# A change to a kernel

A Trainium2 kernel in raw Bass. Each change is traced through the code before it is run; then its result is given, and at the end why.

## The inputs

From the reference program:

~~~python
kernel_name = 'mk_xattn_ffn_d1_seqx_r4_4fec20'
~~~

The reference program's inputs, by name, type and shape:

~~~text
x: float32 [2, 1024, 256]
ctx_1024: float32 [2, 64, 256]
mask_BxS2_bk0: bool [2, 64]
L0_xattn_ln_x_w: float32 [256]
L0_xattn_ln_x_b: float32 [256]
L0_xattn_ln_l_w: float32 [256]
L0_xattn_ln_l_b: float32 [256]
L0_xattn_Wq: float32 [256, 512]
L0_xattn_Wkv: float32 [256, 1024]
L0_xattn_q_scale: float32 [64]
L0_xattn_k_scale: float32 [64]
L0_xattn_Wo: float32 [512, 256]
L0_xattn_ln_o_w: float32 [256]
L0_xattn_ln_o_b: float32 [256]
L0_ffn_router_w: float32 [256, 16]
L0_ffn_expert_bias: float32 [16]
L0_ffn_shared_w1: float32 [1, 256, 1024]
L0_ffn_shared_w2: float32 [1, 256, 1024]
L0_ffn_shared_w3: float32 [1, 1024, 256]
L0_ffn_routed_w1: float32 [16, 256, 256]
L0_ffn_routed_w2: float32 [16, 256, 256]
L0_ffn_routed_w3: float32 [16, 256, 256]
~~~

## The kernel

This version passes the check below. Parts that the changes do not touch are left out, as marked.

~~~python
from contextlib import ExitStack
import concourse.bass as bass
from concourse import mybir
F32 = mybir.dt.float32
F32R = mybir.dt.float32r
I32 = mybir.dt.int32
ACT = mybir.ActivationFunctionType
ALU = mybir.AluOpType
AX = mybir.AxisListType
B, S, D = 2, 1024, 256
M = 64
H, DH = 8, 64
INNER = H * DH
P = 128
DK = D // P
TQ = S // P
TK = TQ + 1
NT = B * TQ
BH = B * H
QC = 512
CH = S // QC
SCALE = 8.0
LN_EPS, L2_EPS = 1e-5, 1e-12
MASKED = -1e30
E, HID = 16, 256
SH = 1024
SU = SH // P
GR = 512
RCOL = 32
RT = P // RCOL
RR = TQ // RT
NG = NT * P // GR
TOP = 2
NS = (TOP * NT * P + E * (P - 1)) // P
NGAT = 3
FAR = 99.0
PAIRS = B * H // 2
NCH = PAIRS * CH
BATCH = 3
PHASES = TK // BATCH
RING = 3
SLOTS = CH * TK
PROBS = 2 * BATCH
TURNS = 5
LAST = 3
ADDS = TK - LAST
def wait(eng, sem, value):
    if isinstance(value, int) and value <= 0:
        return
    eng.wait_ge(sem, value)
def build(nc, x, ctx, mask, ln_x_w, ln_x_b, ln_l_w, ln_l_b, wq, wkv, q_scale, k_scale, wo,
          ln_o_w, ln_o_b, router_w, expert_bias, sw1, sw2, sw3, rw1, rw2, rw3, out, dbg=None):
    es = ExitStack()
    def sb(name, shape, dt=F32, stack=es):
        return stack.enter_context(nc.sbuf_tensor(name, shape, dt))
    def sem(name):
        return es.enter_context(nc.semaphore(name))
    xs_dram = nc.dram_tensor("slot_rows", (NS * P, D), F32, kind="Internal").ap()
    ys_dram = nc.dram_tensor("slot_results", (NS * P, D), F32, kind="Internal").ap()
    rec_dram = nc.dram_tensor("row_sum_reciprocals", (2, 2 * QC), F32, kind="Internal").ap()
# ... lines 61 to 70 left out
    wr = sb("wr", [P, DK, RCOL])
# ... lines 72 to 101 left out
    early.enter_context(nc.sbuf_tensor("rest_of_first", [P, (nc.sbuf_bytes_remaining - first_end) // 4], F32))
# ... lines 103 to 132 left out
    xfT = sb("xfT", [P, DK, NT * P], stack=ffn)
# ... lines 134 to 137 left out
    if nc.sbuf_bytes_remaining > att_end:
        ffn.enter_context(nc.sbuf_tensor("rest_of_att", [P, (nc.sbuf_bytes_remaining - att_end) // 4], F32))
    w12s = sb("w12s", [P, DK, 2, SH], stack=ffn)
    ffn.close()
    rt = ExitStack()
    W12_AT = 4 * (B * H * TQ * DH + 3 * NT * D)
    CST_AT = 4 * (TQ + 2 * TK) * B * INNER
    rt.enter_context(nc.sbuf_tensor("below_consts", [P, CST_AT // 4], F32))
# ... lines 146 to 151 left out
    onehot = [sb(f"onehot{k}", [P, NT, E], stack=rt) for k in range(TOP)]
    logits = sb("logits", [P, RR, B * P], stack=rt)
    score = sb("score", [P, NT, E], stack=rt)
    sel = sb("sel", [P, NT, E], stack=rt)
# ... lines 156 to 172 left out
    PER_E = 4 * DK * 2 * HID
    OVER_C = (CST_AT - W12_AT) // PER_E
    OVER_R = (CST_AT + cst_bytes - W12_AT) // PER_E
    OVER_END = -(-(CST_AT + rt_bytes - W12_AT) // PER_E)
    rt.close()
    early.close()
    bank = [es.enter_context(nc.psum_tensor(f"bank{i}", [P, 512], F32)) for i in range(8)]
# ... lines 180 to 194 left out
    xres_loaded = [sem(f"xres_loaded{i}") for i in range(2)]
    y_made, y_used, cvar_ready, crs_ready = sem("y_made"), sem("y_used"), sem("cvar_ready"), sem("crs_ready")
    xf_ready, xf_turned, xf_moved = sem("xf_ready"), sem("xf_turned"), sem("xf_moved")
    logits_made, logits_ready, logits_turned = sem("logits_made"), sem("logits_ready"), sem("logits_turned")
    d_consts, score_ready, taken_ready, counts_made, routed = (sem("d_consts"), sem("score_ready"),
                                                              sem("taken_ready"), sem("counts_made"), sem("routed"))
# ... lines 201 to 211 left out
    NC_CONST = 10
    def pair_loop(eng, body, n):
        body(0)
        with eng.Fori(1, n - 1) as t:
            body(t)
        body(n - 1)
    def inside(s):
        return not isinstance(s, int) or 0 <= s < NS
    def slot_loop(eng, body):
        for c in range(4):
            body(c, 0, c)
        with eng.Fori(1, NS // 4) as i:
            for c in range(4):
                body(4 * i + c, i, c)
        for s in range(NS // 4 * 4, NS + 1):
            body(s, s // 4, s % 4)
    ROUNDS = {1: (None, None, 0, 1), 2: (2, 3, 4, 5), 3: (6, 7, 8, 9), 4: (10, 11, 12, 13), 5: (14, 15, 16, None)}
    NROUND = CH * TQ + 1
    TURN_AT = {0: (0, 1), 1: (2, 3, 4)}
    K_LEFT, K_RIGHT, Q_LEFT, Q_RIGHT, K_CTX = range(TURNS)
    ring_at, ring_order = {}, []
    def ring_put(*key):
        ring_at[key] = len(ring_order)
        ring_order.append(key)
    def ring_rounds(i, numbers):
        for r in numbers:
            if r is not None:
                ring_put("piece", i, r, 0)
                ring_put("piece", i, r, 1)
    for g in range(TURNS):
        ring_put("turn", 0, g)
    ring_rounds(0, range(NROUND))
    for i in range(PAIRS):
        ring_put("neg", i)
        for f in range(CH * PHASES):
            if i + 1 < PAIRS:
                for g in TURN_AT.get(f, ()):
                    ring_put("turn", i + 1, g)
                ring_rounds(i + 1, ROUNDS.get(f, ()))
            if f == PHASES:
                ring_put("sum", 2 * i)
            if f == 0 and i:
                ring_put("sum", 2 * i - 1)
    ring_put("sum", NCH - 1)
    def ring_freed(n):
        return sum(key[0] != "sum" for key in ring_order[:n])
    def ring_kept(n):
        return sum(key[0] == "sum" for key in ring_order[:max(n, 0)])
    def ring_bank(u):
        return bank[4 + u % RING]
    O_BANK = 7
    LOW, HIGH = slice(0, DH), slice(DH, P)
    GB = NG - 1
    FIRST = 2
    EARLY = FIRST
    COUNT_AT = 15
    def beside(n):
        t = FIRST + n // 2
        return t if n >= 0 and n % 2 == 0 and t < TQ else None
    def cbanks(t, late=False):
        i = 4 if t == 0 else 2 if t == EARLY and not late else 6
        return bank[i], bank[i + 1]
    block = es.enter_context(nc.Block())
    @block.sync
    def _(sp):
        c = consts_loaded
        def load_x(t, kind):
            wait(sp, x_used, t)
            for b in range(B):
                if kind == "latent":
                    sp.dma_start(xin[:, b, :], x[b, bass.ds(t * P, P), :]).then_inc(x_loaded, 16)
                else:
                    for r in range(P // M):
                        sp.dma_start(xin[r * M:(r + 1) * M, b, :], ctx[b, :, :]).then_inc(x_loaded, 16)
        load_x(0, "latent")
        for k in range(DK):
            sp.dma_start(wqkv[:, k, 0:INNER], wq[k * P:(k + 1) * P, :]).then_inc(w_loaded, 16)
            sp.dma_start(wqkv[:, k, INNER:], wkv[k * P:(k + 1) * P, :]).then_inc(w_loaded, 16)
        for r in range(2):
            sp.dma_start(qks[r * DH:(r + 1) * DH, 0:1], q_scale.rearrange("(p a) -> p a", a=1)).then_inc(c, 16)
            sp.dma_start(qks[r * DH:(r + 1) * DH, 1:2], k_scale.rearrange("(p a) -> p a", a=1)).then_inc(c, 16)
        for b in range(B):
            sp.dma_start(mask_i[:, b:b + 1], mask[b, :].rearrange("(m a) -> m a", a=1)).then_inc(c, 16)
        for r in (0, DH):
            sp.dma_start(maskrow_i[r:r + 1, :, :], mask.rearrange("(a b) m -> a b m", a=1)).then_inc(c, 16)
        sp.dma_start(ebias[:, :], expert_bias.rearrange("(a d) -> a d", a=1).to_broadcast([P, E])).then_inc(c, 16)
        sp.dma_start(wr[:, :, 0:E], router_w.rearrange("(k p) e -> p k e", p=P)).then_inc(c, 16)
        with sp.Fori(1, TQ) as t:
            load_x(t, "latent")
        load_x(TQ, "context")
        sp.wait_ge(masks_made, 1)
        for s in range(NS):
            sp.dma_start(xs_dram[s * P:(s + 1) * P, :], zrow[:, :]).then_inc(xs_zeroed, 16)
        for w, src in enumerate((sw1, sw2)):
            sp.dma_start(w12s[:, :, w, :], src[0].rearrange("(k p) h -> p k h", p=P)).then_inc(w12s_loaded, 16)
        def spread_sums(m):
            sp.wait_ge(sum_kept, m + 1)
            wait(sp, rec_ready, m)
            for rows in (LOW, HIGH):
                sp.dma_start(spread[rows, :], rec[rows.start:rows.start + 1, m % 2, :]
                             .rearrange("a (p c) -> a p c", c=2 * QC // P)).then_inc(sum_spread, 16)
        def repeat_rec(m):
            sp.wait_ge(rec_ready, m + 1)
            sp.dma_start(rec_dram[m % 2, :].rearrange("(p c) -> p c", p=P), spread_rec[:, :]).then_inc(rec_stored, 16)
            sp.wait_ge(rec_stored, 16 * (m + 1))
            for h, rows in enumerate((LOW, HIGH)):
                sp.dma_start(rec[rows, m % 2, :], rec_dram[m % 2:m % 2 + 1, h * QC:(h + 1) * QC].to_broadcast([DH, QC]))\
                    .then_inc(rec_loaded, 16)
# ... lines 320 to 326 left out
        def load_res(t):
            wait(sp, xres_used, t - 1)
            for b in range(B):
                sp.dma_start(xres[:, t % 2, b, :], x[b, bass.ds(t * P, P), :]).then_inc(xres_loaded[t % 2], 16)
# ... lines 331 to 339 left out
        def load_w12(e):
            sp.dma_start(w12r[:, e, :, 0:HID], rw1[e].rearrange("(k p) h -> p k h", p=P)).then_inc(wr_loaded, 16)
            sp.dma_start(w12r[:, e, :, HID:], rw2[e].rearrange("(k p) h -> p k h", p=P)).then_inc(wr_loaded, 16)
# ... lines 343 to 356 left out
        def slot(s, i, c):
            if inside(s + 3):
                wait(sp, slot_turned, s)
                sp.dma_start(xsl[:, (c + 3) % 4, :], xs_dram[bass.ds((s + 3) * P, P), :])\
                    .then_inc(slot_loaded[(c + 3) % 4], 16)
            if inside(s - 1):
                sp.wait_ge(yo_ready, s)
                sp.dma_start(ys_dram[bass.ds((s - 1) * P, P), :], yo[:, (c + 1) % 2, :])\
                    .then_inc(yo_stored[(c + 1) % 2], 16)
# ... lines 366 to 375 left out
    def _(pool):
# ... lines 377 to 379 left out
        g.memset(ident[:, :], 0.0)
        g.memset(wr[:, :, E:], 0.0)
        g.drain()
        g.affine_select(out=ident[:, :], in_=ident[:, :], compare_op=ALU.not_equal, fill=1.0,
                        base=0, pattern=[[-1, P]], channel_multiplier=1)
        g.drain().then_inc(ident_made, 1)
        def deviations(made, count, ready):
            pool.wait_ge(made, count)
            g.tensor_tensor(sd[:, :, :], mv[:, :, 1:2], eps[:, :, :], ALU.add)
            g.drain()
            g.tensor_tensor(rs[:, :, :], sd[:, :, :], half[:, :, :], ALU.pow).then_inc(ready, 1)
# ... lines 391 to 399 left out
        def stage_a(t):
            deviations(var_ready, 2 * t + 3, rs_ready)
            if not (isinstance(t, int) and t == TQ - 1):
                deviations(var_ready, 2 * t + 4, rs_ready)
        stage_a(0)
# ... lines 405 to 448 left out
        def add_bias(t):
            pool.wait_ge(xres_loaded[t % 2], 32 * (t // 2 + 1))
            g.tensor_tensor(xres[:, t % 2, :, :], xres[:, t % 2, :, :], lno[:, 1, :].unsqueeze(1).to_broadcast([P, 2, D]),
                            ALU.add).then_inc(xres_ready, 1)
# ... lines 453 to 461 left out
        for n in range(NT):
            for k in range(TOP):
                g.indirect_dma_start(out=xs_dram, out_offset=bass.IndirectOffsetOnAxis(ap=posi[:, n, k:k + 1], axis=0),
                                     in_=xf[:, n, :], in_offset=None).then_inc(scattered, 16)
        for p in range(2):
            pool.wait_ge(yo_stored[p], 16 * ((NS + 1 - p) // 2))
# ... lines 468 to 474 left out
    def _(pe):
        mm_ = nc.tensor.matmul
        pe.wait_ge(ident_made, 1)
        def turn_x(t):
            pe.wait_ge(xnorm_ready, t + 1)
            for c in range(B):
                for k in range(DK):
                    last = nc.tensor.transpose(bank[c][:, k * P:(k + 1) * P], xn2[:, c, k * P:(k + 1) * P], ident[:, :])
                last.then_inc(xt_turned, 1)
        def project(n, c, j):
            made, used = ((q_made, q_used), (k_made, k_used), (v_made, v_used))[j]
            pe.wait_ge(xT_ready, n + 1)
            wait(pe, used, n - 1)
            for k in range(DK):
                last = mm_(bank[2 + 3 * c + j][:, :], xT[:, c, k, :], wqkv[:, k, j * INNER:(j + 1) * INNER],
                           start=(k == 0), stop=(k == DK - 1))
            last.then_inc(made, 1)
        turn_x(0)
        def stage_a(t):
            for j in range(3):
                project(2 * t, 0, j)
            for j in range(2):
                project(2 * t + 1, 1, j)
            turn_x(t + 1)
            project(2 * t + 1, 1, 2)
        pe.wait_ge(w_loaded, 16 * 2 * DK)
        pair_loop(pe, stage_a, TQ)
        for c in range(B):
# ... lines 503 to 508 left out
        def ring_slot(*key):
            u = ring_at[key]
            if u >= RING:
                wait(pe, ring_used, ring_freed(u + 1 - RING))
                wait(pe, sum_kept, ring_kept(u + 1 - RING))
            return ring_bank(u)
        def turn_heads(i, g):
            b, j = divmod(i, PAIRS // B)
            cols = slice(j * P, (j + 1) * P)
            src, first, n = {K_LEFT: (kn, 0, 4), K_RIGHT: (kn, 4, 4), K_CTX: (kn, TQ, 1),
                             Q_LEFT: (on, 0, 4), Q_RIGHT: (on, 4, 4)}[g]
            dst = ring_slot("turn", i, g)
            for a in range(n):
                last = nc.tensor.transpose(dst[:, a * P:(a + 1) * P], src[:, first + a, b, cols], ident[:, :])
            last.then_inc(ring_made, 1)
        def piece_round(i, r):
            p, b = i % 2, i // (PAIRS // B)
            two = [ring_slot("piece", i, r, h) for h in range(2)]
            if r < CH * TQ:
                t, c = divmod(r, CH)
                if r == 0:
                    pe.wait_ge(ring_used, ring_freed(ring_at[("turn", i, Q_LEFT)] + 1))
                if t == TQ // 2 and c == 0:
                    pe.wait_ge(ring_used, ring_freed(ring_at[("turn", i, Q_RIGHT)] + 1))
                for h, rows in enumerate((LOW, HIGH)):
                    mm_(two[h][:, :], q_hi[p][rows, t * P:(t + 1) * P], k_hi[p][rows, c * QC:(c + 1) * QC],
                        start=True, stop=True).then_inc(ring_made, 1)
            else:
                pe.wait_ge(ring_used, ring_freed(ring_at[("turn", i, K_CTX)] + 1))
                for h, rows in enumerate((LOW, HIGH)):
                    mm_(two[h][:, :].rearrange("p (t m) -> p t m", m=M), firstrow[rows, :],
                        maskrow[rows, b, :].unsqueeze(1).to_broadcast([DH, TQ, M]),
                        start=True, stop=False, skip_group_check=True)
                for t in range(TQ):
                    for h, rows in enumerate((LOW, HIGH)):
                        last = mm_(two[h][:, t * M:(t + 1) * M], q_hi[p][rows, t * P:(t + 1) * P],
                                   k_hi[p][rows, S:S + M], start=False, stop=(t == TQ - 1), skip_group_check=True)
                        if t == TQ - 1:
                            last.then_inc(ring_made, 1)
        def turn_neg(i):
            dst = ring_slot("neg", i)
            pe.wait_ge(neg_ready, i + 1)
            nc.tensor.transpose(dst[:, 0:P], zneg[:, :, :].rearrange("p a d -> p (a d)"), ident[:, :])\
                .then_inc(ring_made, 1)
        def score_slot(i, s):
# ... lines 554 to 561 left out
            for lhs, rhs in ((k_hi[p], q_hi[p]), (k_hi[p], q_lo[p]), (k_lo[p], q_hi[p])):
                for h, rows in enumerate((LOW, HIGH)):
                    mm_(two[h][:, :], lhs[rows, keys], rhs[rows, queries], start=(lhs is k_hi[p] and rhs is q_hi[p]),
                        stop=False)
            if s == 0:
# ... lines 567 to 569 left out
            for h, rows in enumerate((LOW, HIGH)):
                mm_(two[h][:, :], ones_r[rows, :], neg_max[rows, queries], start=False, stop=True)\
                    .then_inc(scores_made, 1)
        def weigh(n):
            m, kt = divmod(n, TK)
            i = m // CH
            b, j = divmod(i, PAIRS // B)
            pe.wait_ge(probs_ready, 2 * (n + 1))
            if kt == 0:
                wait(pe, o_kept, m)
            for h, rows in enumerate((LOW, HIGH)):
                last = mm_(bank[O_BANK][rows, :], vn[:, kt, b, (2 * j + h) * DH:(2 * j + h + 1) * DH],
                           prob[:, n % PROBS, h, :], start=(kt == 0), stop=(kt == TK - 1))
            last.then_inc(pv_done, 1)
        def total(m):
            dst = ring_slot("sum", m)
            pe.wait_ge(summed, ADDS * (m + 1))
            for h, rows in enumerate((LOW, HIGH)):
                last = mm_(dst[rows, :], ones_r[:, 0:DH].bitcast(F32), acc[:, m % 2, h, :], start=True, stop=True)
            last.then_inc(ring_made, 1)
        for g in range(TURNS):
            turn_heads(0, g)
        for r in range(NROUND):
            piece_round(0, r)
        def stage_b(i):
            more = i + 1 < PAIRS
            turn_neg(i)
            for f in range(CH * PHASES):
                rounds = ROUNDS.get(f, (None,) * 4) if more else (None,) * 4
                if more:
                    for g in TURN_AT.get(f, ()):
                        turn_heads(i + 1, g)
                if rounds[0] is not None:
                    piece_round(i + 1, rounds[0])
                for a in range(BATCH):
                    score_slot(i, BATCH * f + a)
                    if rounds[a + 1] is not None:
                        piece_round(i + 1, rounds[a + 1])
                for a in range(BATCH):
                    n = SLOTS * i + BATCH * (f - 1) + a
                    if n >= 0:
                        weigh(n)
                if f == PHASES:
                    total(2 * i)
                if f == 0 and i:
                    total(2 * i - 1)
        for i in range(PAIRS):
            stage_b(i)
        for a in range(BATCH):
            weigh(SLOTS * PAIRS - BATCH + a)
        total(NCH - 1)
        pe.wait_ge(o_ready, NCH)
        pe.wait_ge(c_loaded, 48)
        def project_o(t):
            if t > EARLY:
                pe.wait_ge(y_used, t)
                if t % RT == 0:
                    pe.wait_ge(logits_ready, t // RT)
            for c in range(B):
                for j in range(4):
                    last = mm_(cbanks(t)[0][:, c * D:(c + 1) * D], on[:, t, c, j * P:(j + 1) * P], wo_sb[:, j, :],
                               start=(c == 0 and j == 0), stop=(j == 3), skip_group_check=True)
            last.then_inc(y_made, 1)
        def turn_xf(t):
            pe.wait_ge(xf_ready, t + 1)
            if t >= EARLY:
                pe.wait_ge(xf_moved, t)
            for c in range(B):
                for k in range(DK):
                    last = nc.tensor.transpose(cbanks(t, True)[1][:, (c * DK + k) * P:(c * DK + k + 1) * P],
                                               xf[:, 2 * t + c, k * P:(k + 1) * P], ident[:, :])
            last.then_inc(xf_turned, 1)
        def route(r):
            pe.wait_ge(xf_moved, RT * (r + 1))
            pe.wait_ge(y_used, RT * (r + 1))
            for k in range(DK):
                for i in range(RT):
                    t = RT * r + i
                    last = mm_(bank[6][i * RCOL:(i + 1) * RCOL, 0:B * P], wr[:, k, :],
                               xfT[:, k, 2 * t * P:(2 * t + 2) * P], start=(k == 0), stop=(k == DK - 1))
            last.then_inc(logits_made, 1)
        def turn_logits():
            pe.wait_ge(logits_ready, RR)
            for r in range(RR):
                for c in range(B):
                    j = B * r + c
                    last = nc.tensor.transpose(bank[6][:, j * P:(j + 1) * P], logits[:, r, c * P:(c + 1) * P],
                                               ident[:, :])
            last.then_inc(logits_turned, 1)
        for t in range(FIRST + 1):
            project_o(t)
        for t in range(FIRST):
            turn_xf(t)
        def count_tokens():
            pe.wait_ge(taken_ready, 1)
            pe.wait_ge(d_consts, 1)
            pe.wait_ge(score_ready, 1)
            mm_(bank[6][:, 0:E], upper[:, :], taken[:, :], start=True, stop=True)
            mm_(bank[7][:, 0:E], allones[:, :], taken[:, :], start=True, stop=True).then_inc(counts_made, 1)
        def hidden(g, u):
            n = SU * g + u
            wait(pe, hid_ready, n - 1)
            for w in range(2):
                for k in range(DK):
                    last = mm_(bank[2 * (u % 2) + w][:, :], w12s[:, k, w, u * P:(u + 1) * P],
                               xfT[:, k, bass.ds(g * GR, GR)], start=(k == 0), stop=(k == DK - 1))
            last.then_inc(hid_made, 1)
        def down(g, u, beside_pair=None):
            pe.wait_ge(hid_ready, SU * g + u + 1)
            if u == 0:
                wait(pe, ysh_added, g)
                pe.wait_ge(w3s_loaded, 16)
            for j in range(4):
                if j == 2 and beside_pair is not None:
                    turn_xf(beside_pair)
                last = mm_(bank[4 + j // 2][:, (j % 2) * D:(j % 2 + 1) * D], gsh[:, u % 2, j * P:(j + 1) * P],
                           w3s[:, u, :], start=(u == 0 and j % 2 == 0), stop=(u == SU - 1), skip_group_check=True)
            if u == SU - 1:
                last.then_inc(ysh_made, 1)
        def shared(g):
            pe.wait_ge(xf_moved, 2 * g + 2)
            for u in range(SU):
                n = SU * g + u
                now, last = beside(n), beside(n - 2)
                if last is not None and last % RT == RT - 1:
                    route(last // RT)
                    if last == TQ - 1:
                        turn_logits()
                if now is not None and now <= EARLY:
                    now = None
                if n == 1:
                    pe.wait_ge(y_used, EARLY + 1)
                if n == COUNT_AT:
                    count_tokens()
                hidden(g, u)
                if now is not None:
                    project_o(now)
                if u:
                    down(g, u - 1, beside(n - 1))
            down(g, SU - 1)
        pe.wait_ge(w12s_loaded, 32)
        for g in range(GB):
            shared(g)
        pe.wait_ge(wr_loaded, 16 * 3 * E)
        pe.wait_ge(routed, 1)
        def turn_slot(s, i, c):
            pe.wait_ge(slot_loaded[c % 4], 16 * (i + c // 4 + 1))
            for k in range(DK):
                last = nc.tensor.transpose(bank[c % 2][:, k * P:(k + 1) * P], xsl[:, c % 4, k * P:(k + 1) * P],
                                           ident[:, :])
            last.then_inc(slot_turned, 1)
        def slot_hidden(s, p):
            pe.wait_ge(slotT_ready, s + 1)
            pe.wait_ge(w_placed, s + 1)
            wait(pe, rg_ready, s - 1)
            for j in range(2 * HID // P):
                for k in range(DK):
                    last = mm_(bank[2 + p][:, j * P:(j + 1) * P], w_slot[:, p, k, j * P:(j + 1) * P], xsT[:, p, k, :],
                               start=(k == 0), stop=(k == DK - 1))
            last.then_inc(rh_made, 1)
        def slot_down(s, p):
            e = nc.tensor.value_load(exps[0:1, bass.ds(s, 1)], min_val=0, max_val=E - 1)
            pe.wait_ge(rg_ready, s + 1)
            wait(pe, yo_ready, s - 1)
            for k in range(HID // P):
                last = mm_(bank[6 + p][:, 0:D], rgT[:, p, k * P:(k + 1) * P], w3r[:, e, k, :],
                           start=(k == 0), stop=(k == HID // P - 1))
            last.then_inc(ry_made, 1)
        def slot(s, i, c):
            if inside(s):
                slot_hidden(s, c % 2)
            if inside(s + 1):
                turn_slot(s + 1, i, c + 1)
            if inside(s - 1):
                slot_down(s - 1, (c + 1) % 2)
# ... lines 745 to 749 left out
    def _(act):
        a = nc.scalar.activation
        for kind, vecs in enumerate(((ln_l_w, ln_l_b), (ln_x_w, ln_x_b))):
            for i, vec in enumerate(vecs):
                for k in range(DK):
                    act.dma_start(lnw[:, kind, i, k:k + 1],
                                  vec[k * P:(k + 1) * P].rearrange("(p a) -> p a", a=1)).then_inc(ln_loaded, 16)
        def affine(n, c, kind):
            act.wait_ge(xt_turned, n + 1)
            wait(act, v_made, n - 1)
            for k in range(DK):
                last = a(xT[:, c, k, :], bank[c][:, k * P:(k + 1) * P], ACT.Identity,
                         scale=lnw[:, kind, 0, k:k + 1], bias=lnw[:, kind, 1, k:k + 1])
            last.then_inc(xT_ready, 1)
        def square(n, c, i):
            wait(act, ssq_ready, n)
            act.wait_ge((q_made, k_made)[i], n + 1)
            a(sq[:, i, :], bank[2 + 3 * c + i][:, :], ACT.Square).then_inc(sq_ready, 1)
        def keep_v(t, n, c):
            act.wait_ge(v_made, n + 1)
            a(vn[:, t, c, :], bank[4 + 3 * c][:, :], ACT.Copy).then_inc(v_used, 1)
        def lengths(n):
            act.wait_ge(ssq_ready, n + 1)
            a(nrm[:, :], ssq[:, :], ACT.Sqrt).then_inc(nrm_ready, 1)
        act.wait_ge(ln_loaded, 16 * 4 * DK)
        for c in range(B):
            affine(c, c, 0)
        def stage_a(t):
            last = isinstance(t, int) and t == TQ - 1
            if not (isinstance(t, int) and t == 0):
                lengths(2 * t - 1)
            square(2 * t, 0, 0)
# ... lines 782 to 786 left out
            for c in range(B):
                affine(2 * t + 2 + c, c, 1 if last else 0)
            keep_v(t, 2 * t + 1, 1)
        pair_loop(act, stage_a, TQ)
        lengths(NT - 1)
        for c in range(B):
            square(NT + c, c, 1)
            keep_v(TQ, NT + c, c)
            lengths(NT + c)
        act.wait_ge(masks_made, 1)
        def round_heads(i, g):
            p = i % 2
            u = ring_at[("turn", i, g)]
            act.wait_ge(ring_made, u + 1)
            if g in (Q_LEFT, Q_RIGHT):
                cols = slice((g - Q_LEFT) * QC, (g - Q_LEFT + 1) * QC)
                last = a(q_hi[p][:, cols], ring_bank(u)[:, :], ACT.Copy, scale=qks[:, 0:1])
            else:
                cols = slice(S, S + P) if g == K_CTX else slice(g * QC, (g + 1) * QC)
                last = a(k_hi[p][:, cols], ring_bank(u)[:, 0:cols.stop - cols.start], ACT.Copy, scale=qks[:, 1:2])
            last.then_inc(hi_ready, 1)
        def exponentials(i, s):
            n = SLOTS * i + s
            kt = s % TK
            old = n - PROBS
            wait(act, pv_done, old + 1)
            if old >= 0:
                m, k = divmod(old, TK)
                if k < ADDS:
                    act.wait_ge(summed, ADDS * m + max(k, 1))
                else:
                    act.wait_ge(tail_ready, m + 1)
            bias = maskf[:, i // (PAIRS // B):i // (PAIRS // B) + 1] if kt == TK - 1 else zero[:, :]
            for h in range(2):
                act.wait_ge(scores_made, 2 * n + h + 1)
                a(prob[:, n % PROBS, h, :], bank[2 * (n % 2) + h][:, :], ACT.Exp, bias=bias).then_inc(probs_ready, 1)
        def keep_sum(m):
            u = ring_at[("sum", m)]
            act.wait_ge(ring_made, u + 1)
            wait(act, o_ready, m - 1)
            a(rec[:, m % 2, :], ring_bank(u)[:, :], ACT.Copy).then_inc(sum_kept, 1)
        def keep_o(m):
            act.wait_ge(pv_done, TK * (m + 1))
            a(o_raw[:, m % 2, :], bank[O_BANK][:, :], ACT.Copy).then_inc(o_kept, 1)
        for g in range(TURNS):
            round_heads(0, g)
        def stage_b(i):
            for s in range(SLOTS):
                f, a_ = divmod(s, BATCH)
                m = 2 * i - 1 if f == 1 else 2 * i if f == PHASES + 1 else -1
                if a_ == 0 and m >= 0:
                    keep_sum(m)
                if a_ == 0 and i + 1 < PAIRS:
                    for g in TURN_AT.get(f, ()):
                        round_heads(i + 1, g)
                exponentials(i, s)
                if a_ == 0 and m >= 0:
                    keep_o(m)
        for i in range(PAIRS):
            stage_b(i)
        def copy_xfT(t):
            act.wait_ge(xf_turned, t + 1)
            src = cbanks(t, True)[1][:, :].rearrange("p (c k n) -> p k c n", c=B, k=DK)
            dst = xfT[:, :, 2 * t * P:(2 * t + 2) * P].rearrange("p k (c n) -> p k c n", c=B)
            a(dst, src, ACT.Copy).then_inc(xf_moved, 1)
        def copy_logits(r):
            act.wait_ge(logits_made, r + 1)
            a(logits[:, r, :], bank[6][:, 0:B * P], ACT.Copy).then_inc(logits_ready, 1)
        def make_scores():
            act.wait_ge(logits_turned, 1)
            for r in range(RR):
                src = bank[6][:, B * r * P:B * (r + 1) * P].rearrange("p (c i e) -> p i c e", c=B, e=RCOL)
                dst = score[:, RT * B * r:RT * B * (r + 1), :].rearrange("p (i c) e -> p i c e", c=B)
                last = a(dst, src[:, :, :, 0:E], ACT.Sigmoid)
            last.then_inc(score_ready, 1)
        for t in range(FIRST):
            copy_xfT(t)
        def shared(g):
            for u in range(SU):
                n = SU * g + u
                last = beside(n - 2)
                if last is not None and last % RT == RT - 1:
                    copy_logits(last // RT)
                    if last == TQ - 1:
                        make_scores()
                act.wait_ge(hid_made, n + 1)
                wait(act, hid_ready, n - 1)
                a(sil[:, u % 2, :], bank[2 * (u % 2)][:, :], ACT.Silu).then_inc(sil_ready, 1)
                if beside(n - 1) is not None:
                    copy_xfT(beside(n - 1))
        for g in range(GB):
            shared(g)
        def copy_slotT(s, p):
            act.wait_ge(slot_turned, s + 1)
            a(xsT[:, p, :, :], bank[p][:, 0:D].rearrange("p (k n) -> p k n", k=DK), ACT.Copy).then_inc(slotT_ready, 1)
        def slot_silu(s, p):
            act.wait_ge(rh_made, s + 1)
            wait(act, rg_ready, s - 1)
            a(sil[:, p, 0:HID], bank[2 + p][:, 0:HID], ACT.Silu).then_inc(rsil_ready, 1)
        def copy_result(s, p, before):
            act.wait_ge(ry_made, s + 1)
            wait(act, yo_stored[p], 16 * before)
            a(yo[:, p, :], bank[6 + p][:, 0:D], ACT.Copy).then_inc(yo_ready, 1)
        def slot(s, i, c):
            if inside(s):
                slot_silu(s, c % 2)
            if inside(s + 1):
                copy_slotT(s + 1, (c + 1) % 2)
            if inside(s - 1):
                copy_result(s - 1, (c + 1) % 2, 2 * i + (c - 1) // 2)
        copy_slotT(0, 0)
        slot_loop(act, slot)
        for g in range(GB, NG):
            shared(g)
    @block.vector
    def _(dve):
        v = nc.vector
        def variances(src, ready):
            for c in range(B):
                v.bn_stats(st[:, c, :], src(c))
            v.drain()
            for c in range(B):
                last = v.bn_aggr(mv[:, c, :], st[:, c, :])
            last.then_inc(ready, 1)
            v.drain()
        def normalise(dst, src, done):
            for c in range(B):
                last = v.tensor_scalar(dst(c), src(c), mv[:, c, 0:1], rs[:, c, :], ALU.subtract, ALU.mult)
            last.then_inc(done, 1)
        def sum_squares(n, latent, sq_at):
            for j, i in enumerate((0, 1) if latent else (1,)):
                dve.wait_ge(sq_ready, sq_at + j + 1)
                last = v.tensor_reduce(ssq[:, i * H:(i + 1) * H], sq[:, i, :].rearrange("p (h d) -> p h d", d=DH),
                                       AX.X, ALU.add)
            last.then_inc(ssq_ready, 1)
        def divide_qk(t, n, c, latent):
            dve.wait_ge(nrm_ready, n + 1)
            v.tensor_scalar(rnr[:, :], nrm[:, :], L2_EPS, None, ALU.max)
            v.drain()
            v.reciprocal(rnr[:, :], rnr[:, :])
            v.drain()
            for i, used, dst in ((0, q_used, on), (1, k_used, kn)) if latent else ((1, k_used, kn),):
                rows = dst[:, t, c, :].rearrange("p (h d) -> p h d", d=DH)
                v.tensor_tensor(rows, bank[2 + 3 * c + i][:, :].rearrange("p (h d) -> p h d", d=DH),
                                rnr[:, i * H:(i + 1) * H].unsqueeze(2).to_broadcast([P, H, DH]),
                                ALU.mult).then_inc(used, 1)
# ... lines 933 to 941 left out
        def stage_a(t):
            begun = not (isinstance(t, int) and t == 0)
            context = isinstance(t, int) and t == TQ - 1
            if begun:
                sum_squares(2 * t - 1, True, 2 * (2 * t - 1))
            dve.wait_ge(x_loaded, 32 * (t + 2) + (32 if context else 0))
            variances(xin_, var_ready)
            if begun:
                divide_qk(t - 1, 2 * t - 1, 1, True)
            if not context:
                dve.wait_ge(rs_ready, 2 * t + 3)
                normalise(xn_, xin_, x_used)
                v.drain()
                variances(xn_, var_ready)
            sum_squares(2 * t, True, 2 * (2 * t))
            dve.wait_ge(rs_ready, 2 * t + (3 if context else 4))
            dve.wait_ge(xt_turned, 2 * t + 2)
            normalise(xn2_, xin_ if context else xn_, xnorm_ready)
            divide_qk(t, 2 * t, 0, True)
        pair_loop(dve, stage_a, TQ)
        sum_squares(NT - 1, True, 2 * (NT - 1))
        divide_qk(TQ - 1, NT - 1, 1, True)
        for c in range(B):
            sum_squares(NT + c, False, 2 * NT + c)
# ... lines 966 to 968 left out
        def split_heads(i, g):
            p = i % 2
            u = ring_at[("turn", i, g)]
            dve.wait_ge(hi_ready, TURNS * i + g + 1)
            if g in (Q_LEFT, Q_RIGHT):
                cols = slice((g - Q_LEFT) * QC, (g - Q_LEFT + 1) * QC)
                hi, lo, scale = q_hi[p], q_lo[p], qks[:, 0:1]
            else:
                cols = slice(S, S + P) if g == K_CTX else slice(g * QC, (g + 1) * QC)
                hi, lo, scale = k_hi[p], k_lo[p], qks[:, 1:2]
            v.scalar_tensor_tensor(lo[:, cols], ring_bank(u)[:, 0:cols.stop - cols.start], scale, hi[:, cols],
                                   ALU.mult, ALU.subtract).then_inc(ring_used, 1)
        def reduce_round(i, r):
            for h in range(2):
                u = ring_at[("piece", i, r, h)]
                dve.wait_ge(ring_made, u + 1)
                if r < CH * TQ:
                    t, c = divmod(r, CH)
                    v.tensor_reduce(mx[:, h, t, c:c + 1], ring_bank(u)[:, :], AX.X, ALU.max).then_inc(ring_used, 1)
                else:
                    v.tensor_reduce(mx[:, h, :, CH], ring_bank(u)[:, :].rearrange("p (t m) -> p t m", m=M), AX.X,
                                    ALU.max).then_inc(ring_used, 1)
        def negate(i):
            v.drain()
            v.tensor_reduce(mm[:, :, :], mx[:, :, :, :], AX.X, ALU.max)
            v.drain()
            if i:
                dve.wait_ge(ring_made, ring_at[("neg", i - 1)] + 1)
            v.tensor_scalar(zneg[:, :, 0:TQ], mm[:, :, :], -1.0, None, ALU.mult).then_inc(neg_ready, 1)
        def keep_neg(i):
            u = ring_at[("neg", i)]
            dve.wait_ge(ring_made, u + 1)
            wait(dve, scores_made, 2 * SLOTS * i)
            for z, done in enumerate((neg_row, ring_used)):
                n = TQ // CH
                v.tensor_tensor(neg_max[:, z * QC:(z + 1) * QC].rearrange("p (t c) -> p t c", c=P),
                                ring_bank(u)[:, 0:P].unsqueeze(1).to_broadcast([P, n, P]),
                                own_tile[:, z * n:(z + 1) * n].unsqueeze(2).to_broadcast([P, n, P]),
                                ALU.mult).then_inc(done, 1)
        def add_tail(m):
            n = TK * m + ADDS
            dve.wait_ge(probs_ready, 2 * (n + 2))
            wait(dve, summed, ADDS * m)
            v.tensor_tensor(tail[:, :, :], prob[:, n % PROBS, :, :], prob[:, (n + 1) % PROBS, :, :], ALU.add)
            v.drain()
            dve.wait_ge(probs_ready, 2 * (n + LAST))
            v.tensor_tensor(tail[:, :, :], tail[:, :, :], prob[:, (n + 2) % PROBS, :, :], ALU.add).then_inc(tail_ready, 1)
        def divide(m):
            i, c = divmod(m, CH)
            b, j = divmod(i, PAIRS // B)
            if m == NCH - 1:
# ... lines 1020 to 1024 left out
                o = bank[O_BANK][:, :]
            else:
                dve.wait_ge(rec_loaded, 32 * (m + 1))
                dve.wait_ge(o_kept, m + 1)
# ... lines 1029 to 1031 left out
        def invert_sums(m):
            dve.wait_ge(sum_spread, 32 * (m + 1))
            wait(dve, rec_stored, 16 * m)
            v.reciprocal(spread_rec[:, :], spread[:, :]).then_inc(rec_ready, 1)
# ... lines 1036 to 1040 left out
        def stage_b(i):
            more = i + 1 < PAIRS
            for f in range(CH * PHASES):
# ... lines 1044 to 1049 left out
                if more:
                    for g in TURN_AT.get(f, ()):
                        split_heads(i + 1, g)
                    for r in ROUNDS.get(f, ()):
                        if r is not None:
                            reduce_round(i + 1, r)
                for m, first in ((2 * i - 1, 0), (2 * i, PHASES)):
                    if f == first + 1 and m >= 0:
                        invert_sums(m)
                    if f == first + 2 and m >= 0:
                        divide(m)
            if more:
# ... lines 1062 to 1068 left out
        def product(g, u):
            n = SU * g + u
            dve.wait_ge(sil_ready, n + 1)
            v.tensor_tensor(gsh[:, u % 2, :], sil[:, u % 2, :], bank[2 * (u % 2) + 1][:, :], ALU.mult).then_inc(hid_ready, 1)
        def add_shared(g):
            dve.wait_ge(ysh_made, g + 1)
            for j in range(2):
                rows = x2[:, 4 * g + 2 * j:4 * g + 2 * j + 2, :]
                last = v.tensor_tensor(rows, bank[4 + j][:, :].rearrange("p (c d) -> p c d", c=2), rows, ALU.add)
            last.then_inc(ysh_added, 1)
            v.drain()
        def stage_c(t):
            y = lambda c: cbanks(t)[0][:, c * D:(c + 1) * D]
            dve.wait_ge(y_made, t + 1)
            variances(y, cvar_ready)
            for c in range(B):
                last = v.scalar_tensor_tensor(yn[:, c, :], y(c), mv[:, c, 0:1], lno[:, 0, :], ALU.subtract, ALU.mult)
            last.then_inc(y_used, 1)
            v.drain()
            dve.wait_ge(xres_ready, t + 1)
            dve.wait_ge(crs_ready, 2 * t + 1)
            for c in range(B):
                last = v.scalar_tensor_tensor(x2[:, 2 * t + c, :], yn[:, c, :], rs[:, c, :], xres[:, t % 2, c, :],
                                              ALU.mult, ALU.add)
            last.then_inc(xres_used, 1)
            v.drain()
            x2_ = lambda c: x2[:, 2 * t + c, :]
            variances(x2_, cvar_ready)
            dve.wait_ge(crs_ready, 2 * t + 2)
            normalise(lambda c: xf[:, 2 * t + c, :], x2_, xf_ready)
        for t in range(FIRST + 1):
            stage_c(t)
        hid = 0
        def shared_product():
            nonlocal hid
            if hid % SU == 0 and hid:
                add_shared(hid // SU - 1)
            product(hid // SU, hid % SU)
            hid += 1
        while beside(hid) is not None:
            shared_product()
            if beside(hid - 1) > EARLY:
                stage_c(beside(hid - 1))
            shared_product()
        dve.wait_ge(score_ready, 1)
        dve.wait_ge(d_consts, 1)
        def over_tiles(ap):
            return ap.unsqueeze(1).to_broadcast([P, NT, E])
        def over_experts(ap):
            return ap.unsqueeze(2).to_broadcast([P, NT, E])
        v.tensor_tensor(sel[:, :, :], score[:, :, :], over_tiles(ebias[:, :]), ALU.add)
        v.drain()
        for k in range(TOP):
            v.tensor_reduce(best[:, :], sel[:, :, :], AX.X, ALU.max)
            v.drain()
            v.tensor_tensor(work[0][:, :, :], sel[:, :, :], over_experts(best[:, :]), ALU.is_equal)
            v.drain()
            v.tensor_tensor(work[0][:, :, :], work[0][:, :, :], over_tiles(number[:, :]), ALU.mult)
            v.drain()
            shared_product()
            v.tensor_reduce(best[:, :], work[0][:, :, :], AX.X, ALU.min)
            v.drain()
            v.tensor_tensor(onehot[k][:, :, :], over_tiles(number[:, :]), over_experts(best[:, :]), ALU.is_equal)
            v.drain()
            if k < TOP - 1:
                v.scalar_tensor_tensor(sel[:, :, :], onehot[k][:, :, :], MASKED, sel[:, :, :], ALU.mult, ALU.add)
                v.drain()
        v.tensor_tensor(work[0][:, :, :], onehot[0][:, :, :], onehot[1][:, :, :], ALU.add)
        v.drain()
        v.tensor_reduce(taken[:, :], work[0][:, :, :].rearrange("p n e -> p e n"), AX.X, ALU.add).then_inc(taken_ready, 1)
        v.memset(work[1][:, 0:1, :], 0.0)
        v.tensor_copy(work[1][:, 1:NT, :], work[0][:, 0:NT - 1, :])
        v.drain()
        src, step = 1, 1
        while step < NT:
            v.tensor_copy(work[1 - src][:, 0:step, :], work[src][:, 0:step, :])
            v.tensor_tensor(work[1 - src][:, step:NT, :], work[src][:, step:NT, :], work[src][:, 0:NT - step, :], ALU.add)
            v.drain()
            src, step = 1 - src, 2 * step
        before = work[src]
        shared_product()
        dve.wait_ge(counts_made, 1)
        v.tensor_scalar(tiles_f[:, :], bank[7][:, 0:E], float(P - 1), None, ALU.add)
        v.drain()
        v.tensor_copy(tiles_i[:, :], tiles_f[:, :])
        v.drain()
        v.tensor_scalar(tiles_i[:, :], tiles_i[:, :], P.bit_length() - 1, None, ALU.logical_shift_right)
        v.drain()
        v.tensor_copy(tiles_f[:, :], tiles_i[:, :])
        v.drain()
        v.tensor_copy(ends[0][:, :], tiles_f[:, :])
        v.drain()
        src, step = 0, 1
        while step < E:
            v.tensor_copy(ends[1 - src][:, 0:step], ends[src][:, 0:step])
            v.tensor_tensor(ends[1 - src][:, step:E], ends[src][:, step:E], ends[src][:, 0:E - step], ALU.add)
            v.drain()
            src, step = 1 - src, 2 * step
        end = ends[src]
        shared_product()
        v.tensor_tensor(offs[:, :], end[:, :], tiles_f[:, :], ALU.subtract)
        v.drain()
        v.tensor_scalar(offs[:, :], offs[:, :], float(P), None, ALU.mult)
        v.drain()
        v.tensor_tensor(offs[:, :], offs[:, :], bank[6][:, 0:E], ALU.add)
# ... lines 1174 to 1183 left out
        v.drain().then_inc(placed, 1)
        shared_product()
        v.tensor_tensor(passed[:, :, :], end[0:1, :].unsqueeze(1).to_broadcast([1, NS + 1, E]),
                        slot_f[:, :].unsqueeze(2).to_broadcast([1, NS + 1, E]), ALU.is_le)
        v.drain()
        v.tensor_reduce(passed_sum[:, :], passed[:, :, :], AX.X, ALU.add)
        v.drain()
        v.tensor_scalar(passed_sum[:, :], passed_sum[:, :], float(E - 1), None, ALU.min)
        v.drain()
        v.tensor_copy(exps[0:1, :], passed_sum[:, :])
        v.drain().then_inc(routed, 1)
        shared_product()
        for k in range(TOP):
            v.tensor_tensor(work[0][:, :, :], onehot[k][:, :, :], score[:, :, :], ALU.mult)
# ... lines 1198 to 1201 left out
        while hid < SU * GB:
            shared_product()
        def place_weights(s, p):
            e = nc.vector.value_load(exps[0:1, bass.ds(s, 1)], min_val=0, max_val=E - 1)
            v.tensor_copy(w_slot[:, p, :, :], w12r[:, e, :, :]).then_inc(w_placed, 1)
        def slot_product(s, p):
            dve.wait_ge(rsil_ready, s + 1)
            wait(dve, ry_made, s - 1)
            v.tensor_tensor(rgT[:, p, :], sil[:, p, 0:HID], bank[2 + p][:, HID:], ALU.mult).then_inc(rg_ready, 1)
        def slot(s, i, c):
            if inside(s):
                slot_product(s, c % 2)
            if inside(s + 2):
                place_weights(s + 2, c % 2)
# ... lines 1216 to 1220 left out
        def combine(n):
            dve.wait_ge(gathered[n % NGAT], 32 * (n // NGAT + 1))
            for k in range(TOP):
                last = v.scalar_tensor_tensor(x2[:, n, :], gat[n % NGAT][:, k, :], gate[:, n, k:k + 1], x2[:, n, :],
                                              ALU.mult, ALU.add)
                if k < TOP - 1:
                    v.drain()
            last.then_inc(combined, 1)
# ... lines 1229 to 1240 left out
_INS = ["x", "ctx_1024", "mask_BxS2_bk0", "L0_xattn_ln_x_w", "L0_xattn_ln_x_b", "L0_xattn_ln_l_w",
# ... lines 1242 to 1245 left out
def kernel(**inputs):
# ... lines 1247 to 1251 left out
    for name in _INS:
# ... lines 1253 to 1256 left out
        args.append(nc.dram_tensor(f"in_{name}", a.shape, mybir.dt.from_np(a.dtype), kind="ExternalInput").ap())
    out = nc.dram_tensor("out", (B, S, D), F32, kind="ExternalOutput").ap()
# ... lines 1259 to 1262 left out
~~~

## The check

Each version is built for the chip and then run in the instruction-level simulator with its race detector on. The run must end, and the outputs must be finite and agree with the reference within bounds. A version can fail by a data race, a semaphore race, a deadlock, NaN or inf, wrong values, a read of memory that it has not written, or a refusal by the build. The simulator fills memory that was never written with NaN and refuses most reads of bytes that still belong to an earlier tile.

## Change 1, to the kernel above

~~~diff
--- before.py
+++ after.py
@@ -264,10 +264,10 @@
     GB = NG - 1
     FIRST = 2
     EARLY = FIRST
-    COUNT_AT = 15
+    COUNT_AT = TQ - FIRST + 4
     def beside(n):
-        t = FIRST + n // 2
-        return t if n >= 0 and n % 2 == 0 and t < TQ else None
+        t = FIRST + n
+        return t if n >= 0 and t < TQ else None
     def cbanks(t, late=False):
         i = 4 if t == 0 else 2 if t == EARLY and not late else 6
         return bank[i], bank[i + 1]
@@ -623,8 +623,6 @@
         def project_o(t):
             if t > EARLY:
                 pe.wait_ge(y_used, t)
-                if t % RT == 0:
-                    pe.wait_ge(logits_ready, t // RT)
             for c in range(B):
                 for j in range(4):
                     last = mm_(cbanks(t)[0][:, c * D:(c + 1) * D], on[:, t, c, j * P:(j + 1) * P], wo_sb[:, j, :],
@@ -639,21 +637,23 @@
                     last = nc.tensor.transpose(cbanks(t, True)[1][:, (c * DK + k) * P:(c * DK + k + 1) * P],
                                                xf[:, 2 * t + c, k * P:(k + 1) * P], ident[:, :])
             last.then_inc(xf_turned, 1)
-        def route(r):
-            pe.wait_ge(xf_moved, RT * (r + 1))
-            pe.wait_ge(y_used, RT * (r + 1))
-            for k in range(DK):
-                for i in range(RT):
-                    t = RT * r + i
-                    last = mm_(bank[6][i * RCOL:(i + 1) * RCOL, 0:B * P], wr[:, k, :],
-                               xfT[:, k, 2 * t * P:(2 * t + 2) * P], start=(k == 0), stop=(k == DK - 1))
+        def route():
+            pe.wait_ge(xf_moved, TQ)
+            pe.wait_ge(y_used, TQ)
+            for r in range(RR):
+                for k in range(DK):
+                    for i in range(RT):
+                        t = RT * r + i
+                        last = mm_(bank[6][i * RCOL:(i + 1) * RCOL, r * B * P:(r + 1) * B * P], wr[:, k, :],
+                                   xfT[:, k, 2 * t * P:(2 * t + 2) * P], start=(k == 0), stop=(k == DK - 1),
+                                   skip_group_check=True)
             last.then_inc(logits_made, 1)
         def turn_logits():
-            pe.wait_ge(logits_ready, RR)
+            pe.wait_ge(logits_ready, 1)
             for r in range(RR):
                 for c in range(B):
                     j = B * r + c
-                    last = nc.tensor.transpose(bank[6][:, j * P:(j + 1) * P], logits[:, r, c * P:(c + 1) * P],
+                    last = nc.tensor.transpose(bank[7][:, j * P:(j + 1) * P], logits[:, r, c * P:(c + 1) * P],
                                                ident[:, :])
             last.then_inc(logits_turned, 1)
         for t in range(FIRST + 1):
@@ -691,10 +691,9 @@
             for u in range(SU):
                 n = SU * g + u
                 now, last = beside(n), beside(n - 2)
-                if last is not None and last % RT == RT - 1:
-                    route(last // RT)
-                    if last == TQ - 1:
-                        turn_logits()
+                if last == TQ - 1:
+                    route()
+                    turn_logits()
                 if now is not None and now <= EARLY:
                     now = None
                 if n == 1:
@@ -849,13 +848,13 @@
             src = cbanks(t, True)[1][:, :].rearrange("p (c k n) -> p k c n", c=B, k=DK)
             dst = xfT[:, :, 2 * t * P:(2 * t + 2) * P].rearrange("p k (c n) -> p k c n", c=B)
             a(dst, src, ACT.Copy).then_inc(xf_moved, 1)
-        def copy_logits(r):
-            act.wait_ge(logits_made, r + 1)
-            a(logits[:, r, :], bank[6][:, 0:B * P], ACT.Copy).then_inc(logits_ready, 1)
+        def copy_logits():
+            act.wait_ge(logits_made, 1)
+            a(logits[:, :, :], bank[6][:, :].rearrange("p (r n) -> p r n", r=RR), ACT.Copy).then_inc(logits_ready, 1)
         def make_scores():
             act.wait_ge(logits_turned, 1)
             for r in range(RR):
-                src = bank[6][:, B * r * P:B * (r + 1) * P].rearrange("p (c i e) -> p i c e", c=B, e=RCOL)
+                src = bank[7][:, B * r * P:B * (r + 1) * P].rearrange("p (c i e) -> p i c e", c=B, e=RCOL)
                 dst = score[:, RT * B * r:RT * B * (r + 1), :].rearrange("p (i c) e -> p i c e", c=B)
                 last = a(dst, src[:, :, :, 0:E], ACT.Sigmoid)
             last.then_inc(score_ready, 1)
@@ -865,10 +864,9 @@
             for u in range(SU):
                 n = SU * g + u
                 last = beside(n - 2)
-                if last is not None and last % RT == RT - 1:
-                    copy_logits(last // RT)
-                    if last == TQ - 1:
-                        make_scores()
+                if last == TQ - 1:
+                    copy_logits()
+                    make_scores()
                 act.wait_ge(hid_made, n + 1)
                 wait(act, hid_ready, n - 1)
                 a(sil[:, u % 2, :], bank[2 * (u % 2)][:, :], ACT.Silu).then_inc(sil_ready, 1)
@@ -1109,7 +1107,7 @@
             shared_product()
             if beside(hid - 1) > EARLY:
                 stage_c(beside(hid - 1))
-            shared_product()
+        shared_product()
         dve.wait_ge(score_ready, 1)
         dve.wait_ge(d_consts, 1)
         def over_tiles(ap):
~~~

### Trace

1. Hunks in order.
- Helpers: `COUNT_AT` becomes 8 - 2 + 4 = 10. `beside(n)` becomes `FIRST + n`, so n = 0..5 gives t = 2..7 (before, only even n did).
- `project_o`: the wait on `logits_ready` goes.
- `route()`: one call, both r, all 512 columns of bank 6. `turn_logits` waits `logits_ready` 1 and writes bank 7.
- PE `shared`: one `route()` and `turn_logits()` where `last == TQ - 1`.
- ACT: `copy_logits()` copies all of bank 6 once; `make_scores` reads bank 7; both are called once.
- DVE: the second `shared_product()` moves out of the loop.

2. Constants: TQ=8, RT=4, RR=2, SU=8, GB=3, NT=16, EARLY=2.
PE trips:
- n=0: `now`=2 becomes None; `hidden(0)`.
- n=1: wait `y_used` 3, `hidden(1)`, `project_o(3)`, `down(0,0,2)`, which holds `turn_xf(2)`.
- n=2: `hidden(2)`, `project_o(4)`, `down` of u=1 with `turn_xf(3)`.
- n=5: `project_o(7)`, `turn_xf(6)`.
- n=6: `now` None, `turn_xf(7)`.
- n=7: `last` = beside(5) = 7, so `route()`, `turn_logits()`, `hidden(7)`, `down(6)`, `down(7)`.

All of t = 3..7 is projected once and t = 2..7 turned once. Each `turn_xf` falls at u = 1..6 of g=0, so the `if u:` guard skips none.

3. Does the DVE order agree? At hid=0: product(0), and beside(0)=2 is not above EARLY. Then product(1), `stage_c(3)`; product(2), `stage_c(4)`; up to product(5), `stage_c(7)`. beside(6) is None, the loop ends, and the moved call makes product(6), hid=7. Stages 3..7 each run once.

4. Can n=1 and n=2 block? `project_o(3)` needs `y_used` 3, which the initial three stages give. `down(0)` needs `hid_ready` 1, and `turn_xf(2)` needs `xf_ready` 3 and `xf_moved` 2, both from the initial work. ACT at n=1 issues sil(1), then `copy_xfT(2)` on `xf_turned` 3, which PE has supplied without needing that copy. At n=2, `project_o(4)` needs `y_used` 4: DVE product(1) needs sil(1), which precedes the copy, and `stage_c(3)` needs `y_made` 4, already issued. `turn_xf(3)` needs `xf_ready` 4 and `xf_moved` 3, the copy above. No cycle appears.

5. Last trips. At n=5 `project_o(7)` needs `y_used` 7 from `stage_c(6)`, which follows product(4). product(4) needs sil(4) and so `hidden(4)`, earlier on PE. At n=6 `down(5)` needs product(5), and `turn_xf(7)` needs `xf_ready` 8 from `stage_c(7)` and `xf_moved` 7 from ACT at n=5. Then ACT at n=6 does sil(6), `copy_xfT(7)`, raising `xf_moved` to 8. The `route()` waits of 8 and 8 are thus reachable.

6. At n=7 PE stops in `turn_logits` until `logits_ready` 1. ACT at n=7 runs `copy_logits()` on `logits_made` 1 before `hid_made` 8, so it does not wait for `hidden(7)`. It then needs `logits_turned` 1, which PE issues next. `hidden(7)` needs `hid_ready` 6. `down(6)` needs `hid_ready` 7: would DVE be parked on `score_ready`? product(6) comes before that wait, so it is not. `down(7)` needs product(7), issued by the k=0 `shared_product()` after scores exist and after sil(7).

7. Is count trip 10 too early or too late? DVE at k=1 has hid=8: `add_shared(0)` waits `ysh_made` 1, given by `down(7)` at the end of g=0, then product(8). That product needs `hidden(8)`, which needs only `hid_ready` 7. `taken_ready` follows product(8). PE at n=9 needs `hid_ready` 8 for `hidden(9)`, and `ysh_added` 1 with `hid_ready` 9 for the down. All precede `taken_ready`. DVE then does product(9), whose `hidden(9)` is already issued before the count, and waits `counts_made`. PE at n=10 counts before `hidden(10)`. A trip later would park DVE against PE only if product(10) were needed first; it comes after `counts_made`, so 10 is exact.

8. Bank 6, whose `logits_ready` wait was removed. `project_o(4)` formerly had to miss the r=0 logits; these no longer exist before all projections are done. Each `project_o(t)` with t above EARLY waits `y_used` t, raised after the last DVE read of the previous y. `route()` waits `y_used` 8. `copy_logits` reads bank 6 after `logits_made`, and the next writer is `count_tokens`, behind `score_ready`, later on ACT than that copy. Closed by `pe.wait_ge(score_ready, 1)`.

9. Bank 7 as the new transpose target. Its last content is the turned t=7, read by `copy_xfT(7)`; `route()` waits `xf_moved` 8 ahead of `turn_logits` on PE. `make_scores` reads after `logits_turned`, and the next write is the allones matmul behind `score_ready`. In between, `hidden` uses banks 0 to 3 and `down` 4 and 5, so no bank conflict arises.

10. Do the `start` flags in `route()` destroy sums? The Trainium skill's PSUM page says a first matmul clears written-bits, not data, over the bank for the quadrants written. Order is r=0, k=0, i=0..3, then k=1, then r=1. For quadrant i, r=0 is complete before r=1 clears bits; its data stays, and r=1 k=1 adds on columns 256..511 that r=1 k=0 set. With r outermost no group is open when cleared. The same page allows different column tiles in one bank. `skip_group_check=True` is given. The four transposes each overwrite their own 128 columns, so clearing bits harms nothing.

11. Shapes. `logits` is [128, 2, 256]; bank 6 rearranged with r=2 is [128, 2, 256]. Output slices are 32 by 256 fp32, within one bank. Column j·128 + 32i + e maps through "(c i e)" to score row 8r + 2i + c = 2t + c, as required. Padding columns of `wr` are zeroed by `g.memset(wr[:, :, E:], 0.0)`. ACT reads PSUM legally.

12. Double buffers at the denser pace. product(n) overwrites gsh[n % 2], read by `down(n-2)`; sil(n) needs `hidden(n)`, issued after `down(n-2)`, and that page says matmuls complete in program order. `copy_xfT` writes columns from 512 up while g=0 reads 0..511; g=1 waits `xf_moved` 4. The stages reuse `mv`, `rs`, `yn` behind their own drains and `crs_ready` waits, as the back-to-back initial stages also must.

13. Products after that: 10, 11, 12, then the loop to 24, with `add_shared(1)` at hid=16 waiting `ysh_made` 2. PE needs `hid_ready` 17 and `ysh_added` 2 for the first `down` of g=2, and DVE raises both behind `ysh_made` 2, which PE has issued by then. No printed wait still asks `logits_ready` or `logits_made` for 2. The unseen lines of SP and Pool (weight loads over the routing buffers, deviations) are left out and not guessed at.

14. Weighing: every renumbered wait is met, `COUNT_AT` fits the product count, and the regrouped routing keeps its sums. The riskiest new access is the transposes into bank 7, closed by `pe.wait_ge(xf_moved, TQ)` before and `score_ready` after. The forecast is a pass, with the remaining doubt in the left-out load and Pool lines.

Verdict before the run: it passes the check (chance of passing: 88 in 100).

### Result

The version passed the check. It also gave the right result on a Trainium2 chip.

## Why change 1 passed

A near version deadlocked:

~~~text
DeadlockException: Deadlock detected!
simulate(): machine quiescent with 45 timeline(s) still parked — deadlock:
  core 0 I-300: parked on SemWait { wait: SyncWait { sync_type: semaphore, id: 142, ant_name: Some("xres_used"), wait_mode: sem_ge_imm, wait_value: Some(5), wait_reg: None }, receive_overhead_ns: 0 }
  core 0 I-4397: parked on SemWait { wait: SyncWait { sync_type: semaphore, id: 153, ant_name: Some("logits_ready"), wait_mode: sem_ge_imm, wait_value: Some(1), wait_reg: None }, receive_overhead_ns: 29 }
[cut]
~~~

From that version to this one (the hunks that bear on the fault; 2 others are left out):

~~~diff
--- before.py
+++ after.py
@@ -624,6 +624,4 @@
             if t > EARLY:
                 pe.wait_ge(y_used, t)
-                if t % RT == 0:
-                    pe.wait_ge(logits_ready, t // RT)
             for c in range(B):
                 for j in range(4):
@@ -640,19 +638,21 @@
                                                xf[:, 2 * t + c, k * P:(k + 1) * P], ident[:, :])
             last.then_inc(xf_turned, 1)
-        def route(r):
-            pe.wait_ge(xf_moved, RT * (r + 1))
-            pe.wait_ge(y_used, RT * (r + 1))
-            for k in range(DK):
-                for i in range(RT):
-                    t = RT * r + i
-                    last = mm_(bank[6][i * RCOL:(i + 1) * RCOL, 0:B * P], wr[:, k, :],
-                               xfT[:, k, 2 * t * P:(2 * t + 2) * P], start=(k == 0), stop=(k == DK - 1))
+        def route():
+            pe.wait_ge(xf_moved, TQ)
+            pe.wait_ge(y_used, TQ)
+            for r in range(RR):
+                for k in range(DK):
+                    for i in range(RT):
+                        t = RT * r + i
+                        last = mm_(bank[6][i * RCOL:(i + 1) * RCOL, r * B * P:(r + 1) * B * P], wr[:, k, :],
+                                   xfT[:, k, 2 * t * P:(2 * t + 2) * P], start=(k == 0), stop=(k == DK - 1),
+                                   skip_group_check=True)
             last.then_inc(logits_made, 1)
         def turn_logits():
-            pe.wait_ge(logits_ready, RR)
+            pe.wait_ge(logits_ready, 1)
             for r in range(RR):
                 for c in range(B):
                     j = B * r + c
-                    last = nc.tensor.transpose(bank[6][:, j * P:(j + 1) * P], logits[:, r, c * P:(c + 1) * P],
+                    last = nc.tensor.transpose(bank[7][:, j * P:(j + 1) * P], logits[:, r, c * P:(c + 1) * P],
                                                ident[:, :])
             last.then_inc(logits_turned, 1)
@@ -692,8 +692,7 @@
                 n = SU * g + u
                 now, last = beside(n), beside(n - 2)
-                if last is not None and last % RT == RT - 1:
-                    route(last // RT)
-                    if last == TQ - 1:
-                        turn_logits()
+                if last == TQ - 1:
+                    route()
+                    turn_logits()
                 if now is not None and now <= EARLY:
                     now = None
~~~

The easiest place to break was `project_o(4)`. With one pair per trip, it runs at n=2. In the near version it still met `pe.wait_ge(logits_ready, t // RT)`, which is 1 for t=4. Yet `route(0)`, whose product `copy_logits(0)` copies, came only when `beside(n - 2)` is 3, at n=3 on the same PE queue. PE waited for work queued behind itself. The message's `logits_ready` wait of 1 (I-4397) fits only this line, since `turn_logits` there asked for `RR`, 2. The wait on `xres_used` 5 (I-300) is likely `load_res(6)`: it needs `stage_c(4)`, which needs the y that `project_o(4)` never made.

This version drops that wait. It stays safe because bank 6 holds no logits until every projection is read: `route()` runs once, at n=7, behind `pe.wait_ge(y_used, TQ)`. Both halves go to separate columns of bank 6. The turned logits go to bank 7 behind `pe.wait_ge(xf_moved, TQ)`. The deciding rule, that a wait placed ahead of its own producer's work on one in-order queue never ends, comes from the code and the message.

The trace in hindsight. Steps 4 and 8 decided it: the trips n=1 and n=2 close, and bank 6 needs no `logits_ready` wait once `route()` follows all projections.

Step 7 is false in "so 10 is exact". Count trip 9 is reachable, as `taken_ready` needs product(8) and `hidden(8)` is issued at n=8. Trip 11 is too: `down(9)` at n=10 needs only product(9), made before the `counts_made` wait. At 12, `down(10)` would need product(10), which follows that wait. So 9 to 11 are free of deadlock by the printed code (9 and 11 not run).

The result settles the doubt in step 13 about left-out SP and Pool lines. Step 12's words on back-to-back stages rested partly on the initial stages doing the same.

To carry over. When a loop is made denser so that work moves to earlier trips, recompute for each wait in the moved work the trip in which the same queue issues what that wait depends on. If the wait is removed, check that the buffer it guarded is now written only after its last reader.
